# A change to a kernel

A Trainium2 kernel in raw Bass. Each change is traced through the code before it is run; then its result is given, and at the end why.

## The inputs

From the reference program:

~~~python
kernel_name = 'mk_lm_tower_d1_tok_ids512_r4_e1dd5a'
~~~

The reference program's inputs, by name, type and shape:

~~~text
x: int32 [16, 256]
L0_tok_pos_table: float32 [512, 128]
L0_tok_nest_table: float32 [16, 128]
L0_tok_seg_table: float32 [8, 128]
L0_tok_W: float32 [384, 128]
L0_attn_w_qkv: float32 [1536, 128]
L0_attn_w_out: float32 [128, 512]
L0_attn_b_out: float32 [128]
L0_attn_proj: float32 [64, 64]
L0_ffn_Wg: float32 [128, 8]
L0_ffn_bg: float32 [8]
L0_ffn_W1: float32 [8, 128, 512]
L0_ffn_b1: float32 [8, 512]
L0_ffn_W2: float32 [8, 512, 128]
L0_ffn_b2: float32 [8, 128]
~~~

## The kernel

This version passes the check below. Parts that the changes do not touch are left out, as marked.

~~~python
from contextlib import ExitStack
import concourse.bass as bass
from concourse import mybir
class Steps:
    def __init__(self, eng, sem):
        self.eng, self.sem, self.base, self.count = eng, sem, 0, 0
    def done(self, instruction):
        self.add(instruction)
        self.wait()
    def add(self, instruction):
        instruction.then_inc(self.sem, 1)
        self.count += 1
    def wait(self):
        self.eng.wait_ge(self.sem, self.base + self.count)
def span(start, size):
    return slice(start, start + size) if isinstance(start, int) else bass.ds(start, size)
def wait(eng, sem, count):
    if not isinstance(count, int) or count > 0:
        eng.wait_ge(sem, count)
def lm_tower_kernel(nc, x, pos_table, nest_table, seg_table, tok_w, w_qkv, w_out, b_out, proj,
                    w_gate, b_gate, w_one, b_one, w_two, b_two, out):
    f32 = mybir.dt.float32
# ... lines 23 to 26 left out
    ALU = mybir.AluOpType
    ACT = mybir.ActivationFunctionType
    AX = mybir.AxisListType
    B, S = x.shape
    P = 128
    D = tok_w.shape[1]
    SEQS = B
    TILES = B * S // P
    HEADS, DH = 8, 64
    HC = HEADS // 2
    HD = HEADS * DH
    NNEST, NSEG = nest_table.shape[0], seg_table.shape[0]
    E = w_gate.shape[1]
    E_BITS = (E - 1).bit_length()
    FF = w_one.shape[2]
    FC = FF // P
    TOP = 2
    LN_EPS, D_EPS, TOP_EPS = 1e-5, 1e-4, 0.01
    SLOT = 32
    PARTS = 3
    TR = SLOT * PARTS
    CHOICES = TOP * B * S
    CAP = B * S + P
    FTILES = CHOICES // P + E
    EMPTY = E * CAP
    EMPTIES = FTILES - CHOICES // P
    SLOTS = EMPTY + EMPTIES * P
    ROW = D + 2 * E
    PLACES = CHOICES + E * P + EMPTIES * P
    L0, L1 = 4, SEQS - 2
    AHEAD = 5
    RING = 6
    def live(n, count=SEQS):
        return not isinstance(n, int) or 0 <= n < count
    def sequences(eng, step, body, per=None):
        for p in range(-2, L0):
            body(p, p % 2, p // 2)
        start = step.base + step.count if step else 0
        with eng.Fori(0, (L1 - L0) // 2) as i:
            if step:
                step.base, step.count = start + i * per, 0
            for a in range(2):
                body(2 * i + L0 + a, a, i + L0 // 2)
            if step:
                assert step.count == per, step.count
        if step:
            step.base, step.count = start + per * ((L1 - L0) // 2), 0
        for p in range(L1, SEQS + 3):
            body(p, p % 2, p // 2)
    def slot_tiles(eng, body, step=None, per=None, groups=None):
        def load(group):
            if groups is None:
                return [None] * (RING + 2)
            word = eng.value_load(groups[0:1, span(group, 1)], min_val=0, max_val=E ** (RING + 2) - 1)
            return [eng.snap((word >> (E_BITS * k)) & (E - 1)) for k in range(RING + 2)]
# ... lines 82 to 100 left out
    with ctx:
        def sb(name, shape, dt=f32):
            return ctx.enter_context(nc.sbuf_tensor(name, shape, dt))
        def pb(name, shape):
            return ctx.enter_context(nc.psum_tensor(name, shape, f32))
        def sem(name):
            return ctx.enter_context(nc.semaphore(name))
        ident = sb("ident", [P, P])
        before = sb("before", [P, P], bf16)
# ... lines 110 to 112 left out
        ln_eps = sb("ln_eps", [P, 2])
        spare = sb("spare", [P, 2])
        zero = sb("zero", [P, 2])
        table_id = sb("table_id", [TR, 1])
        expert_id = sb("expert_id", [P, E])
        expert_at = sb("expert_at", [P, E + 1])
        token_id = sb("token_id", [P, TILES])
# ... lines 120 to 162 left out
        stats = sb("stats", [P, 2, 6])
        moments = sb("moments", [P, 2, 2, 2])
# ... lines 165 to 169 left out
        qk_max = sb("qk_max", [P, 2, HEADS])
        q_prime = sb("q_prime", [P, 2, HD])
        k_prime = sb("k_prime", [P, 2, HD])
# ... lines 173 to 175 left out
        d_sum = sb("d_sum", [P, HEADS])
        d_inv = sb("d_inv", [P, HEADS])
# ... lines 178 to 180 left out
        stats2 = sb("stats2", [P, 2, 6])
        moments2 = sb("moments2", [P, 2, 2, 2])
        rstd2 = sb("rstd2", [P, 2, 2])
        shift2 = sb("shift2", [P, 2, 2])
        rows = sb("rows", [P, 2, 2, ROW])
        x2T = sb("x2T", [P, 2, S])
        logits = sb("logits", [P, 2, E])
        top = sb("top", [P, 2, E])
        top_id = sb("top_id", [P, 2, E], u32)
        below = sb("below", [P, 2, E])
        exps = sb("exps", [P, 2, E])
        chosen = sb("chosen", [P, 2, TOP, E])
        chosen_w = sb("chosen_w", [P, 2, TOP, E])
        chosen_at = sb("chosen_at", [P, 2, TOP, E])
        mask = sb("mask", [P, 2, E], bf16)
        denom = sb("denom", [P, 2])
        weight = sb("weight", [P, 2, TOP])
        next_row = sb("next_row", [P, E])
        row_at = sb("row_at", [P, 2, E])
        row_id = sb("row_id", [P, 2, 2, TOP], i32)
# ... lines 201 to 227 left out
        Y_TILES = 8
        y_first = w1_all[:, :, :].rearrange("p e (t d) -> p (e t) d", d=D)
        y_second = b1_all[:, :].rearrange("p (t d) -> p t d", d=D)
        ps_q = pb("ps_q", [P, HD])
        ps_k = pb("ps_k", [P, HD])
        ps_vc = pb("ps_vc", [P, HD])
        ps_qT = pb("ps_qT", [P, HD])
        ps_out = pb("ps_out", [P, 2, HD])
# ... lines 236 to 239 left out
        ids_dram = nc.dram_tensor("ids_dram", [2, B, S], bf16)
        slots_dram = nc.dram_tensor("slots_dram", [SLOTS, ROW], f32)
        y_dram = nc.dram_tensor("y_dram", [PLACES, D], f32)
# ... lines 243 to 253 left out
        s_pool = sem("pool_chain")
# ... lines 255 to 265 left out
        s_h = sem("h_ready")
        s_mom, s_rstd = sem("moments_ready"), sem("rstd_ready")
# ... lines 268 to 270 left out
        s_q, s_k, s_v = sem("q_done"), sem("k_done"), sem("v_done")
        s_qs, s_ks = sem("q_shifted"), sem("k_shifted")
        s_qp, s_kp, s_vo = sem("q_prime_ready"), sem("k_prime_ready"), sem("v_ready")
        s_c, s_cr = sem("context_done"), sem("context_ready")
        s_qT, s_qTr = sem("qT_done"), sem("qT_ready")
        s_o, s_or = sem("out_done"), sem("heads_out_ready")
        s_oT, s_oTr = sem("oT_done"), sem("oT_ready")
        s_y, s_h2 = sem("y_done"), sem("h2_ready")
        s_mom2, s_rstd2 = sem("moments2_ready"), sem("rstd2_ready")
        s_xhat2 = sem("xhat2_ready")
        s_x2T, s_x2Tr = sem("x2T_done"), sem("x2T_ready")
        s_lg, s_lgr = sem("logits_done"), sem("logits_read")
        s_below, s_exps = sem("logits_below_top"), sem("gate_exps_ready")
        s_mask = sem("mask_ready")
        s_rank, s_rankr = sem("ranks_done"), sem("ranks_read")
        s_id = sem("row_ids_ready")
        s_slots = [sem(f"rows_in_slots{a}") for a in range(2)]
        s_w1h, s_w1l = sem("w1_hi_ready"), sem("w1_lo_ready")
        s_empty = sem("empty_rows_in_slots")
        s_tiles = sem("slot_tiles_known")
# ... lines 291 to 303 left out
        EMB_DMAS, ATT_DMAS, FFN_DMAS, GATE_DMAS = 8, 4, 3, 2
        @block.sync
        def _(sp):
# ... lines 307 to 314 left out
            for r in range(2):
                sp.dma_start(proj_diag[DH * r:DH * r + DH, DH * r:DH * r + DH], proj[:, :]).then_inc(s_att_w, 16)
            for r in range(PARTS):
                sp.dma_start(bias_rows[SLOT * r:SLOT * r + 1, :], b_out.rearrange("(o d) -> o d", o=1))\
# ... lines 319 to 346 left out
            def load_slots(n, at):
                sp.dma_start(slot_rows[:, n % RING, :], slots_dram[bass.ds(at, P), :]).then_inc(s_slot[n % RING], 16)
            for n in range(AHEAD - 2):
                load_slots(n, sp.value_load(tile_row[0:1, n:n + 1], min_val=0, max_val=SLOTS - P))
            def load_ahead(n, a, i, before, after):
                if live(n + AHEAD, FTILES):
                    b = (a + AHEAD) % RING
                    wait(sp, s_yb, n + AHEAD - RING + 1)
                    at = sp.value_load(tile_row[0:1, span(n + AHEAD, 1)], min_val=0, max_val=SLOTS - P)
                    sp.dma_start(slot_rows[:, b, :], slots_dram[bass.ds(at, P), :]).then_inc(s_slot[b], 16)
# ... lines 357 to 366 left out
        def _(pool):
# ... lines 368 to 375 left out
            nc.gpsimd.memset(minus_half[:, :], -0.5)
            nc.gpsimd.memset(ln_eps[:, :], LN_EPS)
            nc.gpsimd.memset(zero[:, :], 0.0)
            for r in range(PARTS):
                step.done(nc.gpsimd.iota(table_id[SLOT * r:SLOT * r + SLOT, :], [[0, 1]], base=0, channel_multiplier=1,
                                         allow_small_or_imprecise_dtypes=True))
            step.done(nc.gpsimd.memset(part_ones[:, :], 0.0))
# ... lines 383 to 385 left out
            for a in range(2):
                nc.gpsimd.memset(v_ones[:, a, :, DH:DH + 1], 1.0).then_inc(s_ctx0, 1)
            nc.gpsimd.memset(ones[:, :], 1.0)
            for r in range(RING):
# ... lines 390 to 409 left out
            def take_wait():
                step.wait()
                step.add(nc.gpsimd.tensor_tensor(spare[:, :], minus_half[:, :], ln_eps[:, :], ALU.add))
            def scale_and_shift(p, a, mom, rs, sh, mom_sem, out_sem):
                pool.wait_ge(mom_sem, p + 1)
                step.done(nc.gpsimd.tensor_tensor(rs[:, a, :], mom[:, a, :, 1], ln_eps[:, :], ALU.add))
                step.done(nc.gpsimd.tensor_tensor(rs[:, a, :], rs[:, a, :], minus_half[:, :], ALU.pow))
                step.done(nc.gpsimd.tensor_tensor(sh[:, a, :], mom[:, a, :, 0], rs[:, a, :], ALU.mult))
                nc.gpsimd.tensor_tensor(sh[:, a, :], zero[:, :], sh[:, a, :], ALU.subtract).then_inc(out_sem, 1)
            def scatter(p, a):
                pool.wait_ge(s_id, p + 1)
                take_wait()
                for j in range(2):
                    for k in range(TOP):
                        nc.gpsimd.indirect_dma_start(
                            slots_dram[:, :], bass.IndirectOffsetOnAxis(row_id[:, a, j, k:k + 1], 0),
                            rows[:, a, j, :], None).then_inc(s_slots[a], 16)
            def sequence(p, a, half):
                if live(p - 3):
                    scatter(p - 3, 1 - a)
                if live(p + 2):
                    scale_and_shift(p + 2, a, moments, rstd, shift, s_mom, s_rstd)
                if live(p - 1):
                    scale_and_shift(p - 1, 1 - a, moments2, rstd2, shift2, s_mom2, s_rstd2)
                if live(p):
                    pool.wait_ge(s_w1h, p + 1)
                    at = span(p * (E * FF // SEQS), E * FF // SEQS)
                    nc.gpsimd.tensor_tensor(w1_lo[:, at], w1_all[:, :, :].rearrange("p e f -> p (e f)")[:, at],
                                            w1_hi[:, at].bitcast(f32), ALU.subtract).then_inc(s_w1l, 1)
            sequences(pool, step, sequence, 14)
            def place_y(n, a, i, before, after):
                if live(n, FTILES):
                    pool.wait_ge(s_yr, n + 1)
                    take_wait()
                    nc.gpsimd.indirect_dma_start(
                        y_dram[:, :], bass.IndirectOffsetOnAxis(place[:, a, :], 0),
                        y[:, a, :], None).then_inc(s_placed[a], 16)
            slot_tiles(pool, place_y, step, RING)
        @block.scalar
        def _(act):
            act.dma_start(qkv_rows[:, :, :], w_qkv.rearrange("(a p) c -> p a c", p=P)).then_inc(s_att_w, 16)
            act.dma_start(out_rows[:, :], w_out[:, :]).then_inc(s_att_w, 16)
            act.dma_start(gate_w[:, :], w_gate[:, :]).then_inc(s_gate_w, 16)
            act.dma_start(gate_b[:, :], b_gate.rearrange("(o d) -> o d", o=1).to_broadcast([P, E])).then_inc(s_gate_w, 16)
            act.wait_ge(s_t1, 1)
            nc.scalar.activation(rows_T[:, :], ps_q[:, 0:2 * P + 2 * TR], ACT.Copy).then_inc(s_t1c, 1)
            act.wait_ge(s_t1, 2)
            nc.scalar.activation(proj_T[:, :], ps_k[:, 0:P], ACT.Copy).then_inc(s_t1c, 1)
            act.wait_ge(s_t1, 3)
            nc.scalar.activation(out_w[:, :, :], ps_qT[:, :], ACT.Copy).then_inc(s_hi, 1)
            act.wait_ge(s_t1, 4)
            nc.scalar.activation(qkv_hi[:, 2, :], ps_vc[:, :], ACT.Copy).then_inc(s_hi, 1)
            act.wait_ge(s_wT, 2)
            nc.scalar.activation(qkv_hi[:, 0, :], ps_out[:, 0, :], ACT.Copy, scale=DH ** -0.5).then_inc(s_hi, 1)
            act.wait_ge(s_wT, 3)
            nc.scalar.activation(qkv_hi[:, 1, :], ps_out[:, 1, :], ACT.Copy).then_inc(s_hi, 1)
            def xT_high(p, a):
                act.wait_ge(s_xT, p + 1)
                wait(act, s_v, 2 * p - 2)
                nc.scalar.activation(xT_hi[:, a, :], ps_ln[:, 0:S], ACT.Copy).then_inc(s_xh, 1)
            def q_exp(t, a):
                act.wait_ge(s_qs, t + 1)
                nc.scalar.activation(q_prime[:, a, :], q_prime[:, a, :], ACT.Exp).then_inc(s_qp, 1)
            def k_exp(t, a):
                act.wait_ge(s_ks, t + 1)
                nc.scalar.activation(k_prime[:, a, :], k_prime[:, a, :], ACT.Exp).then_inc(s_kp, 1)
            def v_copy(t, a):
                act.wait_ge(s_v, t + 1)
                wait(act, s_c, t - 1)
                nc.scalar.activation(v_ones[:, a, :, 0:DH], ps_vc[:, :].rearrange("p (h d) -> p h d", h=HEADS),
                                     ACT.Copy).then_inc(s_vo, 1)
            def qT_copy(t, a):
                act.wait_ge(s_qT, t + 1)
                wait(act, s_o, t - 1)
                nc.scalar.activation(qT[:, a, :, :], ps_qT[:, :], ACT.Copy).then_inc(s_qTr, 1)
            def context_copy(t, a):
                act.wait_ge(s_c, t + 1)
                nc.scalar.activation(context[0:DH, a, :, 0, :], ps_ctx[0:DH], ACT.Copy)
                nc.scalar.activation(context[DH:P, a, :, 1, :], ps_ctx[DH:P], ACT.Copy).then_inc(s_cr, 1)
            def oT_copy(t, a):
                act.wait_ge(s_oT, t + 1)
                nc.scalar.activation(oT[:, a, :, :], ps_oy[:, :], ACT.Copy).then_inc(s_oTr, 1)
            def x2T_copy(p, a):
                act.wait_ge(s_x2T, p + 1)
                nc.scalar.activation(x2T[:, a, :], ps_ln[:, 0:S], ACT.Copy).then_inc(s_x2Tr, 1)
            def w1_high(p):
                at = span(p * (E * FF // SEQS), E * FF // SEQS)
                nc.scalar.activation(w1_hi[:, at], w1_all[:, :, :].rearrange("p e f -> p (e f)")[:, at],
                                     ACT.Copy).then_inc(s_w1h, 1)
            def normalize(p, a, rs, sh, dst, rstd_sem, out_sem):
                act.wait_ge(rstd_sem, p + 1)
                for k in range(2):
                    last = nc.scalar.activation(dst(k), h[:, span(2 * p + k, 1), :].rearrange("p o d -> p (o d)"),
                                                ACT.Identity, bias=sh[:, a, k:k + 1], scale=rs[:, a, k:k + 1])
                last.then_inc(out_sem, 1)
            def sequence(p, a, half):
                for j in range(2):
                    t = 2 * p + j
                    if j == 1 and live(p - 2):
                        x2T_copy(p - 2, a)
                    if live(p):
                        context_copy(t, j)
                    if live(t - 1, TILES):
                        oT_copy(t - 1, 1 - j)
                    if j == 0 and live(p + 1):
                        wait(act, s_xT, p)
                        normalize(p + 1, 1 - a, rstd, shift, lambda k: xhat[:, 1 - a, k, :], s_rstd, s_xhat)
                    if live(t + 1, TILES):
                        q_exp(t + 1, 1 - j)
                    if j == 0 and live(p + 1):
                        xT_high(p + 1, 1 - a)
                    if j == 0 and live(p - 2):
                        wait(act, s_slots[a], 16 * 2 * TOP * (half - 1))
                        normalize(p - 2, a, rstd2, shift2, lambda k: rows[:, a, k, 0:D], s_rstd2, s_xhat2)
                    if live(t + 1, TILES):
                        k_exp(t + 1, 1 - j)
                    if live(t + 1, TILES):
                        v_copy(t + 1, 1 - j)
                    if live(t + 1, TILES):
                        qT_copy(t + 1, 1 - j)
                    if j == 1 and live(p):
                        w1_high(p)
                    if j == 1 and live(p - 2):
                        act.wait_ge(s_below, p - 1)
                        nc.scalar.activation(exps[:, :, :], below[:, :, :], ACT.Exp).then_inc(s_exps, 1)
            act.wait_ge(s_ctx0, 3)
            act.wait_ge(s_w1, 16)
            sequences(act, None, sequence)
            def slot_tile(n, a, i, before, after):
                if live(n, FTILES):
                    act.wait_ge(s_hT, n + 1)
                    wait(act, s_down, n - 1)
                    nc.scalar.activation(hT[:, a % 2, :, :], ps_hT[:, :], ACT.Relu).then_inc(s_hTr, 1)
                if live(n + 2, FTILES):
                    act.wait_ge(s_sT, n + 3)
                    wait(act, s_up, n + 1)
                    nc.scalar.activation(sT_hi[:, a % 2, :], ps_slot[:, 0:P], ACT.Copy).then_inc(s_sh, 1)
                if live(n - 2, FTILES):
# ... lines 548 to 554 left out
            for c in range(TILES // Y_TILES):
                act.wait_ge(s_tot, c + 1)
                act.dma_start(out.rearrange("b s d -> (b s) d")[c * Y_TILES * P:(c + 1) * Y_TILES * P, :]
                              .rearrange("(j p) d -> p j d", p=P),
                              y_first[:, c * Y_TILES:c * Y_TILES + Y_TILES, :]).then_inc(s_out, 16)
            act.wait_ge(s_out, 16 * TILES // Y_TILES)
        @block.vector
        def _(dve):
# ... lines 563 to 602 left out
            nc.vector.tensor_tensor(qkv_lo[:, 1, :], ps_out[:, 1, :], qkv_hi[:, 1, :].bitcast(f32),
                                    ALU.subtract).then_inc(s_wTc, 1)
            def hot(p, a):
                wait(dve, s_emb, p - 1)
                nc.vector.tensor_scalar(one_hot[:, a, :], row_of[:, span(p * S, S)], table_id[:, 0:1], None,
                                        ALU.is_equal).then_inc(s_hot, 1)
            def stats_of(p, st):
                for j in range(2):
                    last = nc.vector.bn_stats(st[:, j, :], h[:, span(2 * p + j, 1), :].rearrange("p o d -> p (o d)"))
                step.add(last)
            def moments_of(a, st, mom, out_sem):
                for j in range(2):
                    last = nc.vector.bn_aggr(mom[:, a, j, :], st[:, j, :])
                last.then_inc(out_sem, 1)
            def embed(p, a):
                dve.wait_ge(s_emb, p + 1)
                nc.vector.tensor_tensor(h[:, span(2 * p, 2), :], ps_ln[:, 0:S].rearrange("p (a d) -> p a d", a=2),
                                        pos_part[:, :, :], ALU.add).then_inc(s_h, 1)
            def xT_low(p, a):
                dve.wait_ge(s_xh, p + 1)
                nc.vector.tensor_tensor(xT_lo[:, a, :], ps_ln[:, 0:S], xT_hi[:, a, :].bitcast(f32),
                                        ALU.subtract).then_inc(s_xl, 1)
            def shift_by_max(t, a, ps, dst, n, done_sem, free_sem, out_sem, between=None):
                heads = ps[:, :].rearrange("p (h f) -> p h f", h=HEADS)
                dve.wait_ge(done_sem, t + 1)
                step.add(nc.vector.tensor_reduce(qk_max[:, n, :], heads, AX.X, ALU.max))
                if between:
                    between()
                step.wait()
                wait(dve, free_sem, t - 1)
                nc.vector.tensor_tensor(dst[:, a, :].rearrange("p (h f) -> p h f", h=HEADS), heads,
                                        qk_max[:, n, :, None].to_broadcast([P, HEADS, DH]),
                                        ALU.subtract).then_inc(out_sem, 1)
            def divide(t, a):
                dve.wait_ge(s_o, t + 1)
                heads = ps_out[:, :, 0:HC * (DH + 1)].rearrange("p r (c d) -> p r c d", c=HC)
                step.done(nc.vector.tensor_scalar(d_sum[:, :].rearrange("p (r c) -> p r c", r=2), heads[:, :, :, DH],
                                                  D_EPS, None, ALU.add))
                step.done(nc.vector.reciprocal(d_inv[:, :], d_sum[:, :]))
                nc.vector.tensor_tensor(
                    heads_out[:, a, :].rearrange("p (r c d) -> p r c d", r=2, c=HC), heads[:, :, :, 0:DH],
                    d_inv[:, :].rearrange("p (r c) -> p r c", r=2)[:, :, :, None].to_broadcast([P, 2, HC, DH]),
                    ALU.mult).then_inc(s_or, 1)
            def residual(t):
                dve.wait_ge(s_y, t + 1)
                at = h[:, span(t, 1), :].rearrange("p o d -> p (o d)")
                nc.vector.tensor_tensor(at, ps_oy[:, 0:D], at, ALU.add).then_inc(s_h2, 1)
            def read_logits(p):
                dve.wait_ge(s_lg, p + 1)
                nc.vector.tensor_tensor(logits[:, :, :], ps_ln[:, 0:2 * E].rearrange("p (j e) -> p j e", j=2),
                                        gate_b[:, None, :].to_broadcast([P, 2, E]), ALU.add).then_inc(s_lgr, 1)
            def choose(p):
                for j in range(2):
                    last = nc.vector.max(top[:, j, :], logits[:, j, :])
                step.done(last)
                nc.vector.tensor_tensor(below[:, :, :], top[:, :, :], top[:, :, 0:1].to_broadcast([P, 2, E]),
                                        ALU.subtract).then_inc(s_below, 1)
                for j in range(2):
                    last = nc.vector.max_index(top_id[:, j, :], top[:, j, :], logits[:, j, :])
                step.done(last)
                step.done(nc.vector.tensor_tensor(
                    chosen[:, :, :, :], expert_id[:, None, None, :].to_broadcast([P, 2, TOP, E]),
                    top_id[:, :, 0:TOP, None].to_broadcast([P, 2, TOP, E]), ALU.is_equal))
                nc.vector.tensor_tensor(mask[:, :, :], chosen[:, :, 0, :], chosen[:, :, 1, :], ALU.add)\
                    .then_inc(s_mask, 1)
            def weigh(p, a):
                dve.wait_ge(s_exps, p + 1)
                step.done(nc.vector.tensor_reduce(denom[:, :], exps[:, :, :], AX.X, ALU.add))
                step.done(nc.vector.scalar_tensor_tensor(denom[:, :], denom[:, :], TOP_EPS, exps[:, :, 1],
                                                         ALU.mult, ALU.add))
                step.done(nc.vector.tensor_scalar(denom[:, :], denom[:, :], 1.0, None, ALU.add))
                step.done(nc.vector.reciprocal(weight[:, :, 0], denom[:, :]))
                step.done(nc.vector.tensor_tensor(weight[:, :, 1], weight[:, :, 0], exps[:, :, 1], ALU.mult))
                step.done(nc.vector.tensor_tensor(chosen_w[:, :, :, :], chosen[:, :, :, :],
                                                  weight[:, :, :, None].to_broadcast([P, 2, TOP, E]), ALU.mult))
                nc.vector.tensor_tensor(rows[:, a, :, D:D + E], chosen_w[:, :, 0, :], chosen_w[:, :, 1, :], ALU.add)
                nc.vector.scalar_tensor_tensor(rows[:, a, :, D + E:ROW], chosen[:, :, 1, :], float(B * S),
                                               token_id[:, span(2 * p, 2), None].to_broadcast([P, 2, E]),
                                               ALU.mult, ALU.add).then_inc(s_id, 1)
            def give_rows(p, a):
                dve.wait_ge(s_rank, p + 1)
                step.done(nc.vector.tensor_tensor(row_at[:, :, :], ps_ln[:, 0:2 * E].rearrange("p (j e) -> p j e", j=2),
                                                  next_row[:, None, :].to_broadcast([P, 2, E]), ALU.add))
                nc.vector.tensor_tensor(next_row[:, :], ps_ln[:, 2 * E:3 * E], next_row[:, :], ALU.add)\
                    .then_inc(s_rankr, 1)
                step.done(nc.vector.tensor_tensor(chosen_at[:, :, :, :], chosen[:, :, :, :],
                                                  row_at[:, :, None, :].to_broadcast([P, 2, TOP, E]), ALU.mult))
                nc.vector.tensor_reduce(row_id[:, a, :, :], chosen_at[:, :, :, :], AX.X, ALU.max)
            def sequence(p, a, half):
                for j in range(2):
                    t = 2 * p + j
                    more = live(t + 1, TILES)
                    if live(t - 2, TILES):
                        residual(t - 2)
                    if j == 1 and live(p + 2):
                        embed(p + 2, a)
                    if j == 0 and live(p - 3):
                        give_rows(p - 3, 1 - a)
                        weigh(p - 3, 1 - a)
                    if j == 1 and live(p - 1):
                        dve.wait_ge(s_h2, 2 * p)
                    if j == 1 and live(p + 2):
                        dve.wait_ge(s_h, p + 3)
                    def statistics():
                        if j == 1 and live(p - 1):
                            stats_of(p - 1, stats2)
                        if j == 1 and live(p + 2):
                            stats_of(p + 2, stats)
                    if more:
                        shift_by_max(t + 1, 1 - j, ps_q, q_prime, 0, s_q, s_qT, s_qs, statistics)
                    elif j == 1:
                        statistics()
                        step.wait()
                    if j == 1 and live(p + 2):
                        moments_of(a, stats, moments, s_mom)
                    if j == 1 and live(p - 1):
                        moments_of(1 - a, stats2, moments2, s_mom2)
                    if more:
                        shift_by_max(t + 1, 1 - j, ps_k, k_prime, 1, s_k, s_c, s_ks)
                    if j == 1 and live(p - 2):
                        read_logits(p - 2)
                        dve.wait_ge(s_lgr, p - 1)
                    if j == 0 and live(p + 1):
                        xT_low(p + 1, 1 - a)
                    if live(p):
                        divide(t, j)
                    if j == 0 and live(p + 2):
                        hot(p + 2, a)
                    if j == 1 and live(p - 2):
                        choose(p - 2)
            dve.wait_ge(s_row, 16 * 2 * PARTS)
            dve.wait_ge(s_gate_w, 16 * GATE_DMAS)
            dve.wait_ge(s_const, 1)
            sequences(dve, step, sequence, 42)
            step.done(nc.vector.tensor_tensor(rows_used[:, :], next_row[:, :], expert_at[:, 0:E], ALU.subtract))
            step.done(nc.vector.tensor_scalar(rows_up[:, :], rows_used[:, :], float(P - 1), None, ALU.add))
            step.done(nc.vector.tensor_scalar(tiles_of[:, :], rows_up[:, :], P.bit_length() - 1, None,
# ... lines 740 to 831 left out
            def embed(p, a):
                pe.wait_ge(s_hot, p + 1)
                wait(pe, s_x2Tr, p - 3)
                for j in range(2):
                    last = nc.tensor.matmul(ps_ln[:, j * D:j * D + D], one_hot[:, a, j * P:j * P + P], table[:, 0, :],
                                            start=True, stop=True)
                last.then_inc(s_emb, 1)
            def x_transpose(p, a):
                pe.wait_ge(s_xhat, p + 1)
                if live(p - 4):
                    pe.wait_ge(s_rankr, p - 3)
                else:
                    pe.wait_ge(s_h, p + 1)
                for j in range(2):
                    last = nc.tensor.transpose(ps_ln[:, j * P:j * P + P], xhat[:, a, j, :], idn)
                last.then_inc(s_xT, 1)
            def product(n, ps, a, j, out_sem):
                for m, (w, xt) in enumerate(((qkv_hi, xT_hi), (qkv_lo, xT_hi), (qkv_hi, xT_lo))):
                    last = nc.tensor.matmul(ps[:, :], xt[:, a, j * P:j * P + P], w[:, n, :], start=(m == 0), stop=(m == 2))
                last.then_inc(out_sem, 1)
            def q_product(t, p, a, j):
                pe.wait_ge(s_xl, p + 1)
                wait(pe, s_qs, t)
                product(0, ps_q, a, j, s_q)
            def k_product(t, a, j):
                wait(pe, s_ks, t)
                product(1, ps_k, a, j, s_k)
            def v_product(t, a, j):
                wait(pe, s_cr, t)
                product(2, ps_vc, a, j, s_v)
            def q_transpose(t, a):
                pe.wait_ge(s_qp, t + 1)
                wait(pe, s_qTr, t)
                for c in range(HC):
                    last = nc.tensor.transpose(ps_qT[:, c * P:c * P + P], q_prime[:, a, c * P:c * P + P], idn)
                last.then_inc(s_qT, 1)
            def context_product(t, a):
                pe.wait_ge(s_kp, t + 1)
                pe.wait_ge(s_vo, t + 1)
                for n in range(HEADS):
                    r = DH * (n % 2)
                    last = nc.tensor.matmul(ps_ctx[r:r + DH, n // 2, :], k_prime[:, a, n * DH:n * DH + DH],
                                            v_ones[:, a, n, :], start=True, stop=True)
                last.then_inc(s_c, 1)
            def out_product(t, a):
                pe.wait_ge(s_cr, t + 1)
                pe.wait_ge(s_qTr, t + 1)
                wait(pe, s_or, t)
                for c in range(HC):
                    at = c % 2 * 2 * (DH + 1)
                    last = nc.tensor.matmul(ps_out[:, c // 2, at:at + 2 * (DH + 1)], qT[:, a, c, :],
                                            context[:, a, c, :, :].rearrange("p r d -> p (r d)"), start=True, stop=True)
                last.then_inc(s_o, 1)
            def o_transpose(t, a):
                pe.wait_ge(s_or, t + 1)
                wait(pe, s_h2, t)
                for c in range(HC):
                    last = nc.tensor.transpose(ps_oy[:, c * P:c * P + P], heads_out[:, a, c * P:c * P + P], idn)
                last.then_inc(s_oT, 1)
            def y_product(t, a):
                pe.wait_ge(s_oTr, t + 1)
                nc.tensor.matmul(ps_oy[:, 0:D], part_ones[:, :], table[:, 1, :], start=True, stop=False)
                for c in range(HC):
                    last = nc.tensor.matmul(ps_oy[:, 0:D], oT[:, a, c, :], out_w[:, c, :], start=False, stop=(c == HC - 1))
                last.then_inc(s_y, 1)
            def x2_transpose(p, a):
                pe.wait_ge(s_xhat2, p + 1)
                if live(p + 3):
                    pe.wait_ge(s_xl, p + 4)
                else:
                    pe.wait_ge(s_rankr, p)
                for j in range(2):
                    last = nc.tensor.transpose(ps_ln[:, j * P:j * P + P], rows[:, a, j, 0:D], idn)
                last.then_inc(s_x2T, 1)
            def gate_product(p, a):
                pe.wait_ge(s_x2Tr, p + 1)
                if live(p + 4):
                    pe.wait_ge(s_h, p + 5)
                for j in range(2):
                    last = nc.tensor.matmul(ps_ln[:, j * E:j * E + E], x2T[:, a, j * P:j * P + P], gate_w[:, :],
                                            start=True, stop=True)
                last.then_inc(s_lg, 1)
            def rank_product(p):
                pe.wait_ge(s_mask, p + 1)
                nc.tensor.matmul(ps_ln[:, 0:E], before[:, :], mask[:, 0, :], start=True, stop=True)
                nc.tensor.matmul(ps_ln[:, E:2 * E], before[:, :], mask[:, 1, :], start=True, stop=False)
                nc.tensor.matmul(ps_ln[:, E:2 * E], ones[:, :], mask[:, 0, :], start=False, stop=True)
                nc.tensor.matmul(ps_ln[:, 2 * E:3 * E], ones[:, :], mask[:, 0, :], start=True, stop=False)
                nc.tensor.matmul(ps_ln[:, 2 * E:3 * E], ones[:, :], mask[:, 1, :], start=False, stop=True)\
                    .then_inc(s_rank, 1)
            def sequence(p, a, half):
                for j in range(2):
                    t = 2 * p + j
                    np_, na, nj = (p, a, 1) if j == 0 else (p + 1, 1 - a, 0)
                    more = live(t + 1, TILES)
                    if live(p):
                        context_product(t, j)
                    if j == 0 and live(p - 3):
                        rank_product(p - 3)
                    if j == 1 and live(p + 2):
                        embed(p + 2, a)
                    if live(t - 1, TILES):
                        o_transpose(t - 1, 1 - j)
                    if more:
                        q_product(t + 1, np_, na, nj)
                        k_product(t + 1, na, nj)
                    if j == 0 and live(p + 1):
                        x_transpose(p + 1, 1 - a)
                    if j == 1 and live(p - 2):
                        gate_product(p - 2, a)
                    if live(p):
                        out_product(t, j)
                    if more:
                        v_product(t + 1, na, nj)
                        q_transpose(t + 1, 1 - j)
                    if live(t - 1, TILES):
                        y_product(t - 1, 1 - j)
                    if j == 0 and live(p - 2):
                        x2_transpose(p - 2, a)
# ... lines 951 to 985 left out
_INS = ['x', 'L0_tok_pos_table', 'L0_tok_nest_table', 'L0_tok_seg_table', 'L0_tok_W', 'L0_attn_w_qkv',
        'L0_attn_w_out', 'L0_attn_b_out', 'L0_attn_proj', 'L0_ffn_Wg', 'L0_ffn_bg', 'L0_ffn_W1', 'L0_ffn_b1',
        'L0_ffn_W2', 'L0_ffn_b2']
_OUT = (16, 256, 128)
def kernel(**inputs):
# ... lines 991 to 996 left out
    for name in _INS:
        a = _np.ascontiguousarray(inputs[name])
        arrays[f"in_{name}"] = a
        args.append(nc.dram_tensor(f"in_{name}", a.shape, _mybir.dt.from_np(a.dtype), kind="ExternalInput").ap())
    args.append(nc.dram_tensor("out", _OUT, _mybir.dt.float32, kind="ExternalOutput").ap())
# ... lines 1002 to 1005 left out
~~~

## The check

Each version is built for the chip and then run in the instruction-level simulator with its race detector on. The run must end, and the outputs must be finite and agree with the reference within bounds. A version can fail by a data race, a semaphore race, a deadlock, NaN or inf, wrong values, a read of memory that it has not written, or a refusal by the build. The simulator fills memory that was never written with NaN and refuses most reads of bytes that still belong to an earlier tile. The race detector takes semaphore waits and drains, with what follows from them, as order. Queue order serves between TensorE's matmuls and transposes, except in the row-tile case below; on another engine it does not order a compute instruction's write after an earlier compute instruction's read, whatever the distance. It also counts as data races, when nothing orders them, two engines on one PSUM bank and 32-partition quadrant, reads included; two matmuls from different row tiles of one tiling mode into one bank and quadrant; and two Pool instructions in which different Q7 cores both read or both write the same 16 partitions, the cores being counted from each operand's start partition. A wait on an engine's compute instruction covers its earlier compute instructions. Most reads of SBUF or PSUM bytes last written under another tensor's name are refused, padding included.

## Change 1, to the kernel above

~~~diff
--- before.py
+++ after.py
@@ -113,6 +113,10 @@
         ln_eps = sb("ln_eps", [P, 2])
         spare = sb("spare", [P, 2])
         zero = sb("zero", [P, 2])
+        one = sb("one", [P, 2])
+        minus_one = sb("minus_one", [P, 2])
+        top_eps = sb("top_eps", [P, 2])
+        second = sb("second", [P, E])
         table_id = sb("table_id", [TR, 1])
         expert_id = sb("expert_id", [P, E])
         expert_at = sb("expert_at", [P, E + 1])
@@ -193,7 +197,9 @@
         chosen_w = sb("chosen_w", [P, 2, TOP, E])
         chosen_at = sb("chosen_at", [P, 2, TOP, E])
         mask = sb("mask", [P, 2, E], bf16)
+        partial = sb("partial", [P, 2, E])
         denom = sb("denom", [P, 2])
+        second_at = sb("second_at", [P, 2, E])
         weight = sb("weight", [P, 2, TOP])
         next_row = sb("next_row", [P, E])
         row_at = sb("row_at", [P, 2, E])
@@ -284,6 +290,7 @@
         s_mask = sem("mask_ready")
         s_rank, s_rankr = sem("ranks_done"), sem("ranks_read")
         s_id = sem("row_ids_ready")
+        s_weighed = sem("weights_ready")
         s_slots = [sem(f"rows_in_slots{a}") for a in range(2)]
         s_w1h, s_w1l = sem("w1_hi_ready"), sem("w1_lo_ready")
         s_empty = sem("empty_rows_in_slots")
@@ -376,6 +383,10 @@
             nc.gpsimd.memset(minus_half[:, :], -0.5)
             nc.gpsimd.memset(ln_eps[:, :], LN_EPS)
             nc.gpsimd.memset(zero[:, :], 0.0)
+            nc.gpsimd.memset(one[:, :], 1.0)
+            nc.gpsimd.memset(minus_one[:, :], -1.0)
+            nc.gpsimd.memset(top_eps[:, :], TOP_EPS)
+            nc.gpsimd.memset(second[:, :], float(B * S))
             for r in range(PARTS):
                 step.done(nc.gpsimd.iota(table_id[SLOT * r:SLOT * r + SLOT, :], [[0, 1]], base=0, channel_multiplier=1,
                                          allow_small_or_imprecise_dtypes=True))
@@ -416,7 +427,29 @@
                 step.done(nc.gpsimd.tensor_tensor(rs[:, a, :], rs[:, a, :], minus_half[:, :], ALU.pow))
                 step.done(nc.gpsimd.tensor_tensor(sh[:, a, :], mom[:, a, :, 0], rs[:, a, :], ALU.mult))
                 nc.gpsimd.tensor_tensor(sh[:, a, :], zero[:, :], sh[:, a, :], ALU.subtract).then_inc(out_sem, 1)
+            def weigh(p, a):
+                pool.wait_ge(s_exps, p + 1)
+                terms, width = exps, E // 2
+                while width:
+                    step.done(nc.gpsimd.tensor_tensor(partial[:, :, 0:width], terms[:, :, 0:width],
+                                                      terms[:, :, width:2 * width], ALU.add))
+                    terms, width = partial, width // 2
+                step.done(nc.gpsimd.tensor_tensor(denom[:, :], partial[:, :, 0], top_eps[:, :], ALU.mult))
+                step.done(nc.gpsimd.tensor_tensor(denom[:, :], denom[:, :], exps[:, :, 1], ALU.add))
+                step.done(nc.gpsimd.tensor_tensor(denom[:, :], denom[:, :], one[:, :], ALU.add))
+                step.done(nc.gpsimd.tensor_tensor(weight[:, :, 0], denom[:, :], minus_one[:, :], ALU.pow))
+                pool.wait_ge(s_mask, p + 1)
+                step.add(nc.gpsimd.tensor_tensor(second_at[:, :, :], chosen[:, :, 1, :],
+                                                 second[:, None, :].to_broadcast([P, 2, E]), ALU.mult))
+                step.done(nc.gpsimd.tensor_tensor(weight[:, :, 1], weight[:, :, 0], exps[:, :, 1], ALU.mult))
+                nc.gpsimd.tensor_tensor(rows[:, a, :, D + E:ROW], second_at[:, :, :],
+                                        token_id[:, span(2 * p, 2), None].to_broadcast([P, 2, E]), ALU.add)
+                step.done(nc.gpsimd.tensor_tensor(chosen_w[:, :, :, :], chosen[:, :, :, :],
+                                                  weight[:, :, :, None].to_broadcast([P, 2, TOP, E]), ALU.mult))
+                nc.gpsimd.tensor_tensor(rows[:, a, :, D:D + E], chosen_w[:, :, 0, :], chosen_w[:, :, 1, :],
+                                        ALU.add).then_inc(s_weighed, 1)
             def scatter(p, a):
+                pool.wait_ge(s_weighed, p + 1)
                 pool.wait_ge(s_id, p + 1)
                 take_wait()
                 for j in range(2):
@@ -426,6 +459,7 @@
                             rows[:, a, j, :], None).then_inc(s_slots[a], 16)
             def sequence(p, a, half):
                 if live(p - 3):
+                    weigh(p - 3, 1 - a)
                     scatter(p - 3, 1 - a)
                 if live(p + 2):
                     scale_and_shift(p + 2, a, moments, rstd, shift, s_mom, s_rstd)
@@ -436,7 +470,7 @@
                     at = span(p * (E * FF // SEQS), E * FF // SEQS)
                     nc.gpsimd.tensor_tensor(w1_lo[:, at], w1_all[:, :, :].rearrange("p e f -> p (e f)")[:, at],
                                             w1_hi[:, at].bitcast(f32), ALU.subtract).then_inc(s_w1l, 1)
-            sequences(pool, step, sequence, 14)
+            sequences(pool, step, sequence, 34)
             def place_y(n, a, i, before, after):
                 if live(n, FTILES):
                     pool.wait_ge(s_yr, n + 1)
@@ -531,6 +565,7 @@
                         w1_high(p)
                     if j == 1 and live(p - 2):
                         act.wait_ge(s_below, p - 1)
+                        wait(act, s_weighed, p - 2)
                         nc.scalar.activation(exps[:, :, :], below[:, :, :], ACT.Exp).then_inc(s_exps, 1)
             act.wait_ge(s_ctx0, 3)
             act.wait_ge(s_w1, 16)
@@ -622,23 +657,24 @@
                 dve.wait_ge(s_xh, p + 1)
                 nc.vector.tensor_tensor(xT_lo[:, a, :], ps_ln[:, 0:S], xT_hi[:, a, :].bitcast(f32),
                                         ALU.subtract).then_inc(s_xl, 1)
-            def shift_by_max(t, a, ps, dst, n, done_sem, free_sem, out_sem, between=None):
-                heads = ps[:, :].rearrange("p (h f) -> p h f", h=HEADS)
+            def head_max(t, ps, n, done_sem):
                 dve.wait_ge(done_sem, t + 1)
-                step.add(nc.vector.tensor_reduce(qk_max[:, n, :], heads, AX.X, ALU.max))
-                if between:
-                    between()
-                step.wait()
+                step.add(nc.vector.tensor_reduce(qk_max[:, n, :], ps[:, :].rearrange("p (h f) -> p h f", h=HEADS),
+                                                 AX.X, ALU.max))
+            def subtract_max(t, a, ps, dst, n, free_sem, out_sem):
                 wait(dve, free_sem, t - 1)
-                nc.vector.tensor_tensor(dst[:, a, :].rearrange("p (h f) -> p h f", h=HEADS), heads,
+                nc.vector.tensor_tensor(dst[:, a, :].rearrange("p (h f) -> p h f", h=HEADS),
+                                        ps[:, :].rearrange("p (h f) -> p h f", h=HEADS),
                                         qk_max[:, n, :, None].to_broadcast([P, HEADS, DH]),
                                         ALU.subtract).then_inc(out_sem, 1)
+            heads = ps_out[:, :, 0:HC * (DH + 1)].rearrange("p r (c d) -> p r c d", c=HC)
+            def divisor(t):
+                dve.wait_ge(s_o, t + 1)
+                step.add(nc.vector.tensor_scalar(d_sum[:, :].rearrange("p (r c) -> p r c", r=2), heads[:, :, :, DH],
+                                                 D_EPS, None, ALU.add))
+            def invert():
+                step.add(nc.vector.reciprocal(d_inv[:, :], d_sum[:, :]))
             def divide(t, a):
-                dve.wait_ge(s_o, t + 1)
-                heads = ps_out[:, :, 0:HC * (DH + 1)].rearrange("p r (c d) -> p r c d", c=HC)
-                step.done(nc.vector.tensor_scalar(d_sum[:, :].rearrange("p (r c) -> p r c", r=2), heads[:, :, :, DH],
-                                                  D_EPS, None, ALU.add))
-                step.done(nc.vector.reciprocal(d_inv[:, :], d_sum[:, :]))
                 nc.vector.tensor_tensor(
                     heads_out[:, a, :].rearrange("p (r c d) -> p r c d", r=2, c=HC), heads[:, :, :, 0:DH],
                     d_inv[:, :].rearrange("p (r c) -> p r c", r=2)[:, :, :, None].to_broadcast([P, 2, HC, DH]),
@@ -651,89 +687,126 @@
                 dve.wait_ge(s_lg, p + 1)
                 nc.vector.tensor_tensor(logits[:, :, :], ps_ln[:, 0:2 * E].rearrange("p (j e) -> p j e", j=2),
                                         gate_b[:, None, :].to_broadcast([P, 2, E]), ALU.add).then_inc(s_lgr, 1)
-            def choose(p):
+            def find_top():
                 for j in range(2):
                     last = nc.vector.max(top[:, j, :], logits[:, j, :])
-                step.done(last)
+                step.add(last)
+            def find_top_ids():
+                for j in range(2):
+                    last = nc.vector.max_index(top_id[:, j, :], top[:, j, :], logits[:, j, :])
+                step.add(last)
+            def below_top():
                 nc.vector.tensor_tensor(below[:, :, :], top[:, :, :], top[:, :, 0:1].to_broadcast([P, 2, E]),
                                         ALU.subtract).then_inc(s_below, 1)
-                for j in range(2):
-                    last = nc.vector.max_index(top_id[:, j, :], top[:, j, :], logits[:, j, :])
-                step.done(last)
+            def choose(p):
+                wait(dve, s_weighed, p)
                 step.done(nc.vector.tensor_tensor(
                     chosen[:, :, :, :], expert_id[:, None, None, :].to_broadcast([P, 2, TOP, E]),
                     top_id[:, :, 0:TOP, None].to_broadcast([P, 2, TOP, E]), ALU.is_equal))
                 nc.vector.tensor_tensor(mask[:, :, :], chosen[:, :, 0, :], chosen[:, :, 1, :], ALU.add)\
                     .then_inc(s_mask, 1)
-            def weigh(p, a):
-                dve.wait_ge(s_exps, p + 1)
-                step.done(nc.vector.tensor_reduce(denom[:, :], exps[:, :, :], AX.X, ALU.add))
-                step.done(nc.vector.scalar_tensor_tensor(denom[:, :], denom[:, :], TOP_EPS, exps[:, :, 1],
-                                                         ALU.mult, ALU.add))
-                step.done(nc.vector.tensor_scalar(denom[:, :], denom[:, :], 1.0, None, ALU.add))
-                step.done(nc.vector.reciprocal(weight[:, :, 0], denom[:, :]))
-                step.done(nc.vector.tensor_tensor(weight[:, :, 1], weight[:, :, 0], exps[:, :, 1], ALU.mult))
-                step.done(nc.vector.tensor_tensor(chosen_w[:, :, :, :], chosen[:, :, :, :],
-                                                  weight[:, :, :, None].to_broadcast([P, 2, TOP, E]), ALU.mult))
-                nc.vector.tensor_tensor(rows[:, a, :, D:D + E], chosen_w[:, :, 0, :], chosen_w[:, :, 1, :], ALU.add)
-                nc.vector.scalar_tensor_tensor(rows[:, a, :, D + E:ROW], chosen[:, :, 1, :], float(B * S),
-                                               token_id[:, span(2 * p, 2), None].to_broadcast([P, 2, E]),
-                                               ALU.mult, ALU.add).then_inc(s_id, 1)
-            def give_rows(p, a):
+            def read_ranks(p):
                 dve.wait_ge(s_rank, p + 1)
                 step.done(nc.vector.tensor_tensor(row_at[:, :, :], ps_ln[:, 0:2 * E].rearrange("p (j e) -> p j e", j=2),
                                                   next_row[:, None, :].to_broadcast([P, 2, E]), ALU.add))
                 nc.vector.tensor_tensor(next_row[:, :], ps_ln[:, 2 * E:3 * E], next_row[:, :], ALU.add)\
                     .then_inc(s_rankr, 1)
-                step.done(nc.vector.tensor_tensor(chosen_at[:, :, :, :], chosen[:, :, :, :],
-                                                  row_at[:, :, None, :].to_broadcast([P, 2, TOP, E]), ALU.mult))
-                nc.vector.tensor_reduce(row_id[:, a, :, :], chosen_at[:, :, :, :], AX.X, ALU.max)
+            def rows_of_choices():
+                step.add(nc.vector.tensor_tensor(chosen_at[:, :, :, :], chosen[:, :, :, :],
+                                                 row_at[:, :, None, :].to_broadcast([P, 2, TOP, E]), ALU.mult))
+            def give_rows(a):
+                nc.vector.tensor_reduce(row_id[:, a, :, :], chosen_at[:, :, :, :], AX.X, ALU.max).then_inc(s_id, 1)
+            def even(p, a):
+                t = 2 * p
+                more = live(t + 1, TILES)
+                ranks = live(p - 3)
+                if live(t - 2, TILES):
+                    residual(t - 2)
+                if ranks:
+                    read_ranks(p - 3)
+                if more:
+                    head_max(t + 1, ps_q, 0, s_q)
+                if ranks:
+                    rows_of_choices()
+                if more or ranks:
+                    step.wait()
+                if more:
+                    subtract_max(t + 1, 1, ps_q, q_prime, 0, s_qT, s_qs)
+                if ranks:
+                    give_rows(1 - a)
+                if more:
+                    head_max(t + 1, ps_k, 1, s_k)
+                    step.wait()
+                    subtract_max(t + 1, 1, ps_k, k_prime, 1, s_c, s_ks)
+                if live(p):
+                    divisor(t)
+                if live(p + 1):
+                    xT_low(p + 1, 1 - a)
+                if live(p):
+                    step.wait()
+                    invert()
+                if live(p + 2):
+                    hot(p + 2, a)
+                if live(p):
+                    step.wait()
+                    divide(t, 0)
+            def odd(p, a):
+                t = 2 * p + 1
+                more = live(t + 1, TILES)
+                if live(t - 2, TILES):
+                    residual(t - 2)
+                if live(p + 2):
+                    embed(p + 2, a)
+                if live(p - 1):
+                    dve.wait_ge(s_h2, 2 * p)
+                if live(p + 2):
+                    dve.wait_ge(s_h, p + 3)
+                if more:
+                    head_max(t + 1, ps_q, 0, s_q)
+                if live(p - 1):
+                    stats_of(p - 1, stats2)
+                if live(p + 2):
+                    stats_of(p + 2, stats)
+                if live(p - 2):
+                    read_logits(p - 2)
+                step.wait()
+                if live(p - 2):
+                    dve.wait_ge(s_lgr, p - 1)
+                if more:
+                    subtract_max(t + 1, 0, ps_q, q_prime, 0, s_qT, s_qs)
+                if live(p + 2):
+                    moments_of(a, stats, moments, s_mom)
+                if live(p - 1):
+                    moments_of(1 - a, stats2, moments2, s_mom2)
+                if more:
+                    head_max(t + 1, ps_k, 1, s_k)
+                if live(p - 2):
+                    find_top()
+                if more or live(p - 2):
+                    step.wait()
+                if more:
+                    subtract_max(t + 1, 0, ps_k, k_prime, 1, s_c, s_ks)
+                if live(p):
+                    divisor(t)
+                if live(p - 2):
+                    find_top_ids()
+                    below_top()
+                if live(p):
+                    step.wait()
+                    invert()
+                if live(p) or live(p - 2):
+                    step.wait()
+                if live(p):
+                    divide(t, 1)
+                if live(p - 2):
+                    choose(p - 2)
             def sequence(p, a, half):
-                for j in range(2):
-                    t = 2 * p + j
-                    more = live(t + 1, TILES)
-                    if live(t - 2, TILES):
-                        residual(t - 2)
-                    if j == 1 and live(p + 2):
-                        embed(p + 2, a)
-                    if j == 0 and live(p - 3):
-                        give_rows(p - 3, 1 - a)
-                        weigh(p - 3, 1 - a)
-                    if j == 1 and live(p - 1):
-                        dve.wait_ge(s_h2, 2 * p)
-                    if j == 1 and live(p + 2):
-                        dve.wait_ge(s_h, p + 3)
-                    def statistics():
-                        if j == 1 and live(p - 1):
-                            stats_of(p - 1, stats2)
-                        if j == 1 and live(p + 2):
-                            stats_of(p + 2, stats)
-                    if more:
-                        shift_by_max(t + 1, 1 - j, ps_q, q_prime, 0, s_q, s_qT, s_qs, statistics)
-                    elif j == 1:
-                        statistics()
-                        step.wait()
-                    if j == 1 and live(p + 2):
-                        moments_of(a, stats, moments, s_mom)
-                    if j == 1 and live(p - 1):
-                        moments_of(1 - a, stats2, moments2, s_mom2)
-                    if more:
-                        shift_by_max(t + 1, 1 - j, ps_k, k_prime, 1, s_k, s_c, s_ks)
-                    if j == 1 and live(p - 2):
-                        read_logits(p - 2)
-                        dve.wait_ge(s_lgr, p - 1)
-                    if j == 0 and live(p + 1):
-                        xT_low(p + 1, 1 - a)
-                    if live(p):
-                        divide(t, j)
-                    if j == 0 and live(p + 2):
-                        hot(p + 2, a)
-                    if j == 1 and live(p - 2):
-                        choose(p - 2)
+                even(p, a)
+                odd(p, a)
             dve.wait_ge(s_row, 16 * 2 * PARTS)
             dve.wait_ge(s_gate_w, 16 * GATE_DMAS)
             dve.wait_ge(s_const, 1)
-            sequences(dve, step, sequence, 42)
+            sequences(dve, step, sequence, 30)
             step.done(nc.vector.tensor_tensor(rows_used[:, :], next_row[:, :], expert_at[:, 0:E], ALU.subtract))
             step.done(nc.vector.tensor_scalar(rows_up[:, :], rows_used[:, :], float(P - 1), None, ALU.add))
             step.done(nc.vector.tensor_scalar(tiles_of[:, :], rows_up[:, :], P.bit_length() - 1, None,
~~~

### Trace

1. The hunks, in order.
 - New SBUF constants `one`, `minus_one`, `top_eps` [P,2] and `second` [P,E].
 - New SBUF scratch `partial` and `second_at` [P,2,E].
 - New semaphore `s_weighed`.
 - Four Pool memsets fill the constants.
 - `weigh` moves from Vector to Pool, using `exps`, `chosen`, `denom`, `weight`, `chosen_w`, `rows`, `token_id`; `scatter` also waits on `s_weighed`.
 - Pool's per-trip count goes from 14 to 34.
 - ScalarE's gate exp gains `wait(act, s_weighed, p - 2)`.
 - Vector's `shift_by_max`, `divide`, `choose` and `give_rows` are split into pieces; `s_id` moves to the `row_id` reduce.
 - Vector's body becomes `even`/`odd`; `read_logits` moves earlier; the count goes from 42 to 30.

2. Constants. The memsets follow `zero` and precede `step.done(nc.gpsimd.iota(table_id...` on Pool. The wait of that `done` covers the earlier Pool instructions, so later Pool reads see written bytes. Space: 3×8 + 32 + 2×64 = 184 bytes per partition, small. `token_id`'s writer is left out; it was read by Vector after `s_const`, and what Pool knows about it cannot be read off the printed lines.

3. Pool count. `vector.max` gives eight values into `top[:, j, :]`, and E_BITS·8 must fit one word, so E = 8. The `while width` loop runs for 4, 2, 1: three `done`. Four more come from mult, add, add, pow. Then `step.add` of `second_at`, and `done` for `weight[...,1]` and `chosen_w`: 10 in all. `take_wait` adds 1 and two `scale_and_shift` add 6: 17 per sequence, 34 per trip of two. It matches `sequences(pool, step, sequence, 34)`.

4. Vector count. Even: `read_ranks` 1, q max 1, `rows_of_choices` 1, k max 1, `divisor` 1, `invert` 1 = 6. Odd: q max 1, two `stats_of` 2, k max 1, `find_top` 1, `divisor` 1, `find_top_ids` 1, `invert` 1, `choose` 1 = 9. Twice 15 is 30, which the assert accepts.

5. Pool operands. All operands are SBUF and fp32, from partition 0 over 128 partitions; `ALU.pow` on Pool with a tensor exponent is already used with `minus_half`. The widest shape is [P,2,TOP,E], three free dims. No PSUM operand appears, so the rule in the Trainium skill's PSUM page that GpSimd cannot touch PSUM is kept. Each core owns the same 16 partitions in every operand.

6. Values. Tree: exps 0..3 + 4..7, then 0..1 + 2..3, then 0 + 1; the in-place step writes the elements it reads as first operand, each trip closed by `done`. `denom` = sum·TOP_EPS + exps[1] + 1, power −1; the same formula. `rows[D+E:]` = chosen₁·B·S + token_id, also unchanged. Only fp32 rounding differs.

7. Dependencies inside `weigh`. `second_at` is only added, but the next `done` waits for a count that includes it. The `rows[D+E:]` write carries no increment, yet the `chosen_w` `done` after it covers it. The last write posts `s_weighed`, and `scatter` waits for p+1 before its DMAs read `rows`. Next-trip overwrites of `partial`, `second_at`, `weight`, `chosen_w` come after those waits.

8. Could Pool overwrite `rows[:, a]` while an earlier scatter DMA reads it? weigh(q) first waits `s_exps` ≥ q+1. ScalarE runs exp(q) in its sequence q+2, after `normalize(p - 2, ...)` waited `s_slots[a]` ≥ 64·(half−1). For q = 4: p = 6, half = 3, 128 = scatters 0 and 2 (four DMAs of 16 each). For q = 15: p = 17, half 8, 448 = scatters 1..13. The buffer is free.

9. `exps` reuse. exp(q) waits `s_weighed` ≥ q, so weigh(0..q−1) have ended. At q = 0 the wait vanishes and nothing has been read. `chosen` reuse: choose(q) waits `s_weighed` ≥ q likewise, and Vector's own read by `rows_of_choices` was followed by `step.wait()`. Pool reads `chosen` after `s_mask` ≥ q+1, posted after `chosen`'s `done`.

10. The removed block held `dve.wait_ge(s_exps, p + 1)`, which used to keep `below` from being rewritten before ScalarE read it. What orders below_top(q+1), in odd(q+3), after exp(q)? In the same odd, `read_logits(p - 2)` waits `s_lg` ≥ q+2; gate_product(q+1) waited `s_x2Tr` ≥ q+2; x2T_copy(q+1) is on ScalarE at sequence q+3, j = 1, behind exp(q) at sequence q+2. A wait on it covers exp(q). At p = 17, `below` for 15: x2T_copy(15) lies behind exp(14) in the same way. The lost wait is replaced.

11. `row_id` reuse and `s_id`. give_rows(q) is reached only after read_ranks(q), hence after `s_mask`, read_logits(q), x2_transpose(q), `s_xhat2`, and normalize(q) with its `s_slots` wait. The reduce reads `chosen_at` after the `if more or ranks: step.wait()`, and now increments `s_id` itself, once per sequence.

12. Early `read_logits`: can it block what it needs? For p = 6 it needs gate_product(4), in PE j = 1 after q_product(14) and k_product(14). Those need xT_low(7), and q/k subtracts through tile 13, all in even(6) or earlier. gate_product also needs `s_h` ≥ 9, from embed(8) earlier in odd(6). x2T_copy(4) starts ScalarE's j = 1 and needs x2_transpose(4), whose `s_xl` ≥ 8 is even(6)'s xT_low(7). Nothing asks for tile 14's subtract. At p = 17, x2_transpose(15) asks `s_rankr` ≥ 15, from read_ranks(14) in even(17).

13. `divisor` ahead of xT_low in even: out_product(2p) needs context, qT and `s_or` of earlier tiles; x_transpose(p+1) before it needs `s_rankr`, posted at the start of even. q_product(2p+1) wants `s_xl` ≥ p+1, the previous xT_low. No cycle. In odd, out_product(2p+1) follows gate_product, which does not need `below_top`.

14. New waits for deadlock. choose(q) at odd(q+2) wants weigh(q−1), first on Pool's sequence q+2. Pool before that needs moments from odd(q+1), w1_high of ScalarE's sequence q+1 and `s_id` from even(q+1). weigh(q−1) itself needs exp(q−1) of ScalarE's sequence q+1 and choose(q−1). The new wait of exp(q) then needs weigh(q−1) only. Everything steps backwards. The tail reaches weigh(15) at p = 18, with even(18) giving row 15.

15. Vector scratch. `qk_max` is rewritten after the other half's `step.wait()`; `d_inv` is rewritten by `invert` after a wait on the later `divisor`; `d_sum`, `top`, `top_id` and `logits` each have a wait between writer and reader, with `dve.wait_ge(s_lgr, p - 1)` for logits. `stats` reach `moments_of` through the unconditional wait in `odd`.

16. PSUM. `ps_ln` keeps its chain embed, `s_h`, gate, `s_lg`, `read_logits`, `s_mask`, rank; an earlier logits read only shortens it. `ps_out` is held for both reads until `s_or`; `ps_q` and `ps_k` until `s_qs` and `s_ks`.

17. Weighing: counts match, values match, and the replaced waits hold on first, middle and last trips. The riskiest new access is the `below` rewrite without `s_exps`, closed by `pe.wait_ge(s_x2Tr, p + 1)` ahead of the logits. The remaining doubt is the left-out writer of `token_id`. The forecast is a pass.

Verdict before the run: it passes the check (chance of passing: 90 in 100).

### Result

The version passed the check.

## Why change 1 passed

A near version failed with a data race:

~~~text
RaceCondition: Single-core race (core 0)
WRITE(exps) without proper synchronization with prior op READ(exps) which is Pool instruction #78, but this WRITE is only synchronized with Pool instructions through #76.
Prior Instruction I-657 :  PL TensorTensor wait:S[gate_exps_ready]>=1 out=[dt.float32@partial_set:[[16, 128], [8, 2], [1, 4]]] in=[dt.float32@exps_set:[[16, 128], [8, 2], [1, 4]], dt.float32@exps_set+4:[[16, 128], [8, 2], [1, 4]]] op=AluOpType.add  update:S[pool_chain]++1
[cut]
~~~

From that version to this one:

~~~diff
--- before.py
+++ after.py
@@ -566,4 +566,5 @@
                     if j == 1 and live(p - 2):
                         act.wait_ge(s_below, p - 1)
+                        wait(act, s_weighed, p - 2)
                         nc.scalar.activation(exps[:, :, :], below[:, :, :], ACT.Exp).then_inc(s_exps, 1)
             act.wait_ge(s_ctx0, 3)
~~~

The change moves the readers of `exps` from Vector to Pool. `exps` is a single buffer that ScalarE rewrites for every sequence. In the earlier kernel the Vector `weigh` ran before the next `below` write, so `act.wait_ge(s_below, p - 1)` also covered the reads. With the readers on Pool, `s_below` no longer covers the latest of them: before exp(q) it covers Pool's `weigh` only through weigh(q - 2).

`wait(act, s_weighed, p - 2)` restores the order. exp(q) runs at p = q + 2 and waits for `s_weighed` ≥ q. That semaphore is posted by the last instruction of Pool's `weigh`, so the waits inside `weigh` put all reads of `exps` ahead of it. At q = 0 nothing has been read yet.

The near version differs only by lacking this line, and its run reports an unsynchronized WRITE(exps) against a Pool read. The named read waits `S[gate_exps_ready]>=1` and writes `partial` with width 4, so it is the first tree add of weigh(0). The writer's line is cut, but the only printed writer is the ScalarE `ACT.Exp`, so it is likely exp(1). Pool was covered only through #76, and the read is #78.

The deciding rule is in the code and the message: a write must be ordered after its last reader's read, here by a wait on that reader's engine. The Trainium skill says that engines run in parallel and synchronize only through semaphores.

On a chip. No chip run of this version is shown, and a pass in the simulator leaves that open.

The trace in hindsight. The forecast was right. Step 9 decided it: it traced exp(q) to `s_weighed` ≥ q, the wait whose absence the near version's race exposes. The counts recompute: 17 per Pool sequence gives 34, and 6 + 9 on Vector gives 30; step 8's 128 and 448 also hold. Step 3's E = 8 was inferred, and the message's strides of 16 and 8 agree with it. Step 17 ranked the `below` rewrite as riskiest, though the near run broke at `exps`, which step 9 had already closed. Step 2 rested on left-out lines for the writer of `token_id`; the pass settles that for the simulator only.

To carry over. When the readers of a single-buffered tensor move to another engine, check whether the writer's wait still covers those readers. A semaphore posted by the old engine no longer orders the overwrite unless that engine had waited, directly or through other engines, for the new engine's last read; where it had not, a wait that covers that read restores the order, as `wait(act, s_weighed, p - 2)` does here.
